# A change to a kernel

A Trainium2 kernel in raw Bass. Each change is traced through the code before it is run; then its result is given, and at the end why.

## The inputs

From the reference program:

~~~python
kernel_name = 'mk_hybrid_d1_jaxref_r8_621e21'
~~~

The reference program's inputs, by name, type and shape:

~~~text
L0_attn_a_q: float32 [4, 1024, 128]
L0_attn_a_w_qs: float32 [128, 1024]
L0_attn_a_w_ks: float32 [128, 1024]
L0_attn_a_w_vs: float32 [128, 1024]
L0_attn_a_w_rel_pos_k: float32 [192, 1024]
L0_attn_a_rel_embed_bias: float32 [1, 8, 1, 128]
L0_attn_a_rel_pos_bias: float32 [1, 8, 1, 128]
L0_attn_a_w_out: float32 [1024, 128]
L0_attn_a_b_out: float32 [128]
L0_attn_b_Wq: float32 [128, 128]
L0_attn_b_bq: float32 [128]
L0_attn_b_Wk: float32 [128, 8]
L0_attn_b_bk: float32 [8]
L0_attn_b_Wv: float32 [128, 8]
L0_attn_b_bv: float32 [8]
L0_attn_b_Wo: float32 [128, 128]
L0_attn_b_bo: float32 [128]
L0_ffn_Wg: float32 [8, 128]
L0_ffn_W1: float32 [8, 512, 128]
L0_ffn_b1: float32 [8, 512]
L0_ffn_Wo: float32 [128, 256]
L0_ffn_bo: float32 [128]
~~~

## The kernel

This version passes the check below. Parts that the changes do not touch are left out, as marked.

~~~python
import math
from contextlib import ExitStack
import numpy as np
import concourse.bass as bass
from concourse import mybir
from concourse.alu_op_type import AluOpType as ALU
F32 = mybir.dt.float32
F32R = mybir.dt.float32r
U32 = mybir.dt.uint32
I32 = mybir.dt.int32
ACT = mybir.ActivationFunctionType
AX = mybir.AxisListType.X
B, L, D = 4, 1024, 128
NT = B * L // 128
H, DK = 8, 128
NF = 96
E, FH = 8, 256
HB, DB = 16, 8
# ... lines 19 to 23 left out
AHEAD = 15
# ... lines 25 to 33 left out
PARTS = ((0, 1), (2,), (3,))
PT = [2 * L // 128 * len(p) + E - 1 for p in PARTS]
PG = [(t + 3) // 4 for t in PT]
PP = [(t + 1) // 2 for t in PT]
MT = PT[0] + 1
SC = float(DK) ** -0.5
SIGNALS = (
    "const b_masked w1_sub tab_cut m_const "
    "d_w d_tab d_tmask    d_late  d_bias d_wo  d_zero d_wb    d_out "
    "ln_t g_mm prod_mm u_mm ga_mm r_mm s_mm t_mm pv_mm out_mm "
    "m_rmm m_tr m_mm m_ftr m_pmm b_pmm b_vmm b_mmm b_nmt b_smm b_pvmm b_ot0 b_ot1 b_at b_omm "
    "ln_sd g_exp wg_hi ws_hi wc_hi tab_hi u_hi ga_hi xn_hi nat_hi "
# ... lines 46 to 52 stand in the diff
    return lambda b, bank: [("ln_stats", p, b), ("ln_total", p, b), ("ln_scale", p, b, 0), ("ln_turn", p, b, 0, bank),
                            ("ln_scale", p, b, 1), ("ln_turn", p, b, 1, bank)]
def gates(g, b):
    return [(u, g, b) for u in ("gt_logits", "gt_best", "gt_place", "gt_share", "gt_combine")]
def ln_rank(p, b):
    return LN_ORDER.index((p, b))
def at(counts, f, part):
    return sum(counts) * f + sum(counts[:part])
def place(f, b):
    part = [b in p for p in PARTS].index(True)
    return [("m_rank", f, b)] + ([("m_slot", f, part)] if b == PARTS[part][-1] else [])
def disp(f, part):
    return [("m_disp", f, n) for b in PARTS[part] for n in range(8 * b, 8 * b + 8)]
def plan_a():
    ln = splits(0)(0, 6)
# ... lines 68 to 87 left out
        for i, it in enumerate(splits(0)(b, 7) + [("x_bias", b)]):
            extra.setdefault(64 * b - 28 + 2 * i, []).append(it)
        for i, it in enumerate(splits(1)(b - 1, 7) + gates(0, b - 1) + place(0, b - 1)):
            extra.setdefault(64 * b + 6 + i, []).append(it)
    for b, part in ((2, 0), (3, 1)):
        for i, it in enumerate(disp(0, part) + [("m_bias", 0, c) for c in PARTS[part]]):
# ... lines 94 to 96 left out
    for s in range(NTI + 6):
# ... lines 98 to 131 left out
            p += [("tlow", pq, jb), ("pv", pq, ja)]
        p += extra.pop(s, [])
# ... lines 134 to 174 stand in the diff
    for i, m in enumerate(rest):
        r.append(m)
        upto = len(few) * (i + 1) // len(rest)
        r += few[at:upto]
        at = upto
    return r
def plan_b():
    def first(b):
        keys = [[("b_keys", b, half, q) for q in range(4)] for half in range(2)]
        return [("b_in", b, 4, 0), ("b_in", b, 4, 1), ("b_in2", b, 4, 0), ("b_in2", b, 4, 1)] + keys[0] + [
            ("b_in", b, 0, 0), ("b_in", b, 0, 1), ("b_in2", b, 0, 0), ("b_in2", b, 0, 1)] + keys[1] + [("b_vals", b)]
    def prepare(n):
        if n > 15:
            return []
        b, g = n // 4, n % 4
        m = [("b_max", b, g, I, q, part) for I in range(7, -1, -1) for q in range(4) for part in range(1 + I // 4)]
        q = [(u, b, g + 1, half) for u in ("b_in", "b_in2") for half in range(2)] if g < 3 else first(b + 1) if b + 1 < B else []
        return spread(m[:32], q) + m[32:]
    def chain(n):
        b, g = n // 4, n % 4
        m = prepare(n + 1)[:AHEAD]
        k = AHEAD // 3
        return m[:k] + [("b_shift", b, g)] + m[k:2 * k] + [("b_shift2", b, g, 0)] + m[2 * k:] + [("b_shift2", b, g, 1)]
# ... lines 198 to 203 left out
    def finish(n):
# ... lines 205 to 207 left out
        for ch in range(2):
            for J in range(4 * ch + 3, -1, -1):
# ... lines 210 to 212 left out
                pw = w
                prev = [("b_pv", b, g, ch, J)]
# ... lines 215 to 221 stand in the diff
               (3, 2): rows[19:22], (3, 3): rows[22:24]}
    for n in range(16):
# ... lines 224 to 231 left out
        for i, it in enumerate(rows_at.get((b, g), [])):
# ... lines 233 to 235 left out
        side = prepare(n + 1)[AHEAD:] + chain(n + 1) if n < 15 else []
# ... lines 237 to 242 left out
        half = len(side) // 2 if g == 1 else len(side)
        side = spread(side[:half], late, 9) + side[half:] if side else late
# ... lines 245 to 263 left out
class Program:
    def __init__(self, nc, dram):
        self.nc, self.dr = nc, dram
        self.ctx = ExitStack()
        with self.ctx as ctx:
            self.S = {n: ctx.enter_context(nc.semaphore(n)) for n in SIGNALS}
            self.d_x = [ctx.enter_context(nc.semaphore(f"d_x{b}")) for b in range(2)]
            self.d_rout = [ctx.enter_context(nc.semaphore(f"d_rout{i}")) for i in range(4)]
            self.d_rin = [ctx.enter_context(nc.semaphore(f"d_rin{i}")) for i in range(NSP)]
            self.d_copy = [ctx.enter_context(nc.semaphore(f"d_copy{i}")) for i in range(2)]
            self.d_spill = [ctx.enter_context(nc.semaphore(f"d_spill{i}")) for i in range(3)]
            self.d_fetch = [ctx.enter_context(nc.semaphore(f"d_fetch{i}")) for i in range(3)]
            self.d_w1 = [ctx.enter_context(nc.semaphore(f"d_w1_{k}")) for k in range(2)]
# ... lines 277 to 282 stand in the diff
            self.plans = plan_a(), plan_f(0, opening) + attention, plan_f(1, [])
            block = ctx.enter_context(nc.Block())
# ... lines 285 to 289 left out
    def memory(self):
        nc = self.nc
        keep = lambda n, s, d=F32: self.ctx.enter_context(nc.sbuf_tensor(n, s, d))
        self.ps = self.ctx.enter_context(nc.psum_tensor("ps", [128, 8, 512], F32))
        self.x = keep("x", [128, NT, 128])
        self.ident = keep("ident", [128, 128])
        self.iota, self.lowmask = keep("iota", [128, E]), keep("lowmask", [128, 2])
        self.xh, self.xl = keep("p_xh", [128, 2 * L], F32R), keep("p_xl", [128, 2 * L], F32R)
        self.xn = keep("p_xn", [128, 4, 128])
        self.st, self.mv = keep("p_st", [128, 8, 6]), keep("p_mv", [128, B + 1, 8, 2])
        self.ve, self.sd, self.rs = keep("p_ve", [128, 8]), keep("p_sd", [128, 8]), keep("p_rs", [128, B + 1, 8])
# ... lines 301 to 307 left out
        self.Wh, self.Wl = keep("w1h", [128, E, 512], F32R), keep("w1l", [128, E, 512], F32R)
# ... lines 309 to 318 left out
        self.sxh, self.sxl = sb("sxh", [128, 2, 512], F32R), sb("sxl", [128, 2, 512], F32R)
        self.xd = sb("xd", [128, 2, 128])
        self.fbo, self.upper, self.ones = sb("fbo", [128, 128]), sb("upper", [128, 128]), sb("ones", [128, 128])
        self.hot, self.both = sb("hot", [128, 2, NT, E]), sb("both", [128, 9, E])
# ... lines 323 to 325 left out
        self.tio, self.mapf, self.mapi = sb("tio", [128, MT]), sb("mapf", [128, MT]), sb("mapi", [128, 3, MT], I32)
        self.slf, self.slot = sb("slf", [128, 2, NT]), sb("slot", [128, 2, NT], U32)
        self.pw = sb("pw", [128, NT, 2])
        self.xsd = [nc.dram_tensor(f"xsd{i}", (PT[i] * 128, 128), F32, kind="Internal").ap() for i in range(3)]
# ... lines 330 to 354 left out
        self.bwh, self.bwl = sb("wh", [128, 6, 128], F32R), sb("wl", [128, 6, 128], F32R)
# ... lines 356 to 365 left out
        self.pst = self.P[:, 0:2, :].rearrange("p a n -> p (a n)")[:, 0:768].rearrange("p (k n) -> p k n", k=6)
        self.os_, self.brl = sb("os", [128, 2, 512]), sb("rl", [128, 2, 4, 4])
# ... lines 368 to 383 stand in the diff
        self.Q.reverse()
    def bottom_row(self, e, out, name, sem, cs):
        v = self.dr[name][:, cs]
        e.dma_start(out[0:127, :], bass.AP(v.tensor, v.offset, [[0, 127], [1, cs.stop - cs.start]])).then_inc(sem, 16)
        e.dma_start(out[127:128, :], v[1:2, :]).then_inc(sem, 16)
    def sync(self, e):
        S, dr = self.S, self.dr
# ... lines 391 to 400 left out
        e.dma_start(self.f0[:, :], bass.AP(dr["feat0"].tensor, 0, [[0, 128], [1, 96]])).then_inc(S["d_bias"], 16)
# ... lines 402 to 407 left out
        e.dma_start(self.bo[:, :], bass.AP(dr["bo_a"].tensor, 0, [[0, 128], [1, 128]])).then_inc(S["d_late"], 16)
        for u in self.plans[0]:
# ... lines 410 to 441 left out
            elif u[0] == "rin":
# ... lines 443 to 448 left out
                src = bass.AP(self.scr.tensor, (t % 4) * 128 * RW + 127, [[RW - 1, 128], [1, L]])
                e.dma_start(self.sp[:, t % NSP, :], src).then_inc(self.d_rin[t % NSP], 16)
        self.first_attention_done(e)
        for plan in self.plans[1:]:
            for u in plan:
                if u[0] == "m_load":
                    self.load_rows(e, u)
# ... lines 456 to 462 stand in the diff
                    e.dma_start(rows, self.gg[f][:, i % 4, 0:k, :]).then_inc(self.d_gs[i % 4], 16)
        xo = dr["out"].rearrange("(n p) d -> p n d", p=128)
        for b in range(B):
            e.wait_ge(S["m_out"], NT + 8 * b + 8)
            e.dma_start(xo[:, 8 * b:8 * b + 8, :], self.x[:, 8 * b:8 * b + 8, :]).then_inc(S["d_out"], 16)
        e.wait_ge(S["d_out"], 16 * B)
    def load_rows(self, e, u):
        S = self.S
# ... lines 471 to 478 stand in the diff
        e.dma_start(self.sx[:, i % 2, 0:k, :], rows).then_inc(self.d_xs[i % 2], 16)
    def first_attention_done(self, e):
        S = self.S
        e.wait_ge(S["x_add"], NQ)
        e.wait_ge(S["g_done"], B - 1)
        e.wait_ge(S["out_mm"], NQ)
        e.wait_ge(S["g_mm"], B - 1)
        e.wait_ge(S["g_exp"], B - 1)
        for t in range(NTI - 4, NTI):
            e.wait_ge(self.d_rout[t % 4], 16 * (t // 4 + 1))
    def gpsimd(self, e):
        S = self.S
        cond = dict(pattern=[[-1, 128]], channel_multiplier=1, base=0)
        e.memset(self.ident[:, :], 0.0).then_inc(S["const"], 1)
# ... lines 493 to 498 left out
        for k, n in enumerate((128, NFB)):
            e.wait_ge(S["tab_hi"], k + 1)
            e.tensor_scalar(self.raw[k], self.raw[k], self.tmask[0:n, 2 * k + 1:2 * k + 2], None, ALU.mult).then_inc(
# ... lines 502 to 504 left out
        for k in range(-1, E):
            if k > 0:
                e.wait_ge(S["w1_lo"], k)
# ... lines 508 to 517 left out
        for i, n0, n in ((0, 0, B * L), (0, B * L, PT[0] * 128 - B * L), (1, 0, PT[1] * 128), (2, 0, PT[2] * 128)):
            e.dma_start(self.xsd[i][n0:n0 + n, :], self.dr["q"][0:n, :]).then_inc(S["d_zero"], 16)
        e.wait_ge(S["w1_lo"], E + 1)
        e.dma_start(self.fbo[:, :], bass.AP(self.dr["bo_f"].tensor, 0, [[0, 128], [1, 128]])).then_inc(S["d_zero"], 16)
# ... lines 522 to 534 left out
        for u in self.plans[1]:
# ... lines 536 to 544 left out
            elif u[0] == "b_load":
# ... lines 546 to 549 left out
                e.dma_start(self.bvo[:, :], bass.AP(dr["bvo_b"].tensor, 0, [[0, 128], [1, 136]])).then_inc(S["d_wb"], 16)
# ... lines 551 to 554 left out
            elif u[0] == "b_zero":
                if u[1]:
                    e.wait_ge(S["m_ftr"], NT)
                    e.wait_ge(S["m_pmm"], NT)
# ... lines 559 to 561 left out
        for u in self.plans[2]:
            self.gpsimd_routed(e, u)
    def gpsimd_routed(self, e, u):
# ... lines 565 to 579 stand in the diff
            if n == 8 * PARTS[part][0]:
                end = at(PP, f, part + 1)
                for p in range(end - 4, end):
                    e.wait_ge(self.d_gs[p % 4], 16 * (p // 4 + 1))
            if i >= 3:
                e.wait_ge(S["m_sum"], i - 2)
            for k in range(2):
                e.indirect_dma_start(self.gb[f][:, i % 3, k, :], None, self.gsd[part],
                                     bass.IndirectOffsetOnAxis(self.slot[:, k, n:n + 1], 0)).then_inc(self.d_gath[i % 3], 16)
    def tensor(self, e):
        self.bank_free = {}
        self.expert = [e.alloc_register(f"expert{i}") for i in range(16)]
# ... lines 592 to 595 left out
    def tensor_side(self, e, u):
        S, ps, free = self.S, self.ps, self.bank_free
        if u[0] == "ln_turn":
            _, p, b, half, bank = u
            n = 2 * ln_rank(p, b) + half + 1
            if n == 1:
                e.wait_ge(S["const"], 2)
# ... lines 603 to 610 stand in the diff
            _, g, b = u
            n = 4 * g + b + 1
            if n == 1:
                e.wait_ge(S["wg_lo"], 1)
            e.wait_ge(S["xn_lo"], 2 * ln_rank(2 * g + 1, b) + 2)
            e.wait_ge(*free[7])
            for k in range(8):
                cs = slice(L * (b % 2) + 128 * k, L * (b % 2) + 128 * k + 128)
                i = mm3(e, ps[:, 7, 8 * k:8 * k + 8], self.xh[:, cs], self.xl[:, cs], self.wgh[:, :], self.wgl[:, :])
            i.then_inc(S["g_mm"], 1)
# ... lines 621 to 626 stand in the diff
            _, f, b = u
            r = B * f + b + 1
            if r == 1:
                e.wait_ge(S["m_const"], 4)
            e.wait_ge(S["m_hot"], r)
# ... lines 632 to 638 left out
        elif u[0] == "m_turn":
            _, f, part, g, bank = u
            i = at(PG, f, part) + g
            e.wait_ge(self.d_xs[i % 2], 16 * (i // 2 + 1))
            e.wait_ge(*free[bank])
            for k in range(min(4, PT[part] - 4 * g)):
                m = e.transpose(ps[:, bank, 128 * k:128 * k + 128], self.sx[:, i % 2, k, :], self.ident[:, :])
# ... lines 646 to 668 stand in the diff
            e.wait_ge(S["m_sum"], i + 1)
            e.wait_ge(*free[bank])
            for k in range(2):
                m = e.transpose(ps[:, bank, 128 * k:128 * k + 128], self.acc[f][:, i % 2, 128 * k:128 * k + 128], self.ident[:, :])
            m.then_inc(S["m_ftr"], 1)
            free[bank] = S["m_tlo"], i + 1
        elif u[0] == "m_proj":
            _, f, n, bank = u
            i = NT * f + n
            e.wait_ge(S["m_tlo"], i + 1)
            if i == 0:
                e.wait_ge(S["w1_lo"], E + 1)
            e.wait_ge(*free[bank])
            yb = ps[:, bank, 0:128]
            for k in range(2):
                cs = slice(128 * k, 128 * k + 128)
                e.matmul(yb, self.th[f][:, i % 2, cs], self.oh[:, k, :], start=k == 0, stop=False)
                e.matmul(yb, self.th[f][:, i % 2, cs], self.ol[:, k, :], start=False, stop=False)
                m = e.matmul(yb, self.tl[f][:, i % 2, cs], self.oh[:, k, :], start=False, stop=k == 1)
            m.then_inc(S["m_pmm"], 1)
            free[bank] = S["m_out"], i + 1
    def tensor_attention_a(self, e):
        S, ps, free = self.S, self.ps, self.bank_free
        xh, xl, ident = self.xh, self.xl, self.ident
        for u in self.plans[0]:
            if u[0] in ("ln_turn", "gt_logits") or u[0][0:2] == "m_":
                self.tensor_side(e, u)
            elif u[0] == "prod":
                _, h, bank = u
                k = lambda w, i: w[:, 128 * i:128 * i + 128]
                wh, wl = self.wsh, self.wsl
# ... lines 700 to 704 left out
                mm3(e, ps[:, bank, 384:512], k(wh, 3), k(wl, 3), k(wh, 4), k(wl, 4)).then_inc(S["prod_mm"], 1)
                free[bank] = S["wc_lo"], h + 1
            elif u[0] in ("u", "g"):
                qd, bank = u[1], u[-1]
                hc, half = qd // 2, qd % 2
                b, slot = hc // H, hc % 3
                cols = slice(L * (b % 2) + 512 * half, L * (b % 2) + 512 * half + 512)
                c0 = 0 if u[0] == "g" else 128 + 128 * u[2]
                wh, wl = self.wc[:, slot, 0, c0:c0 + 128], self.wc[:, slot, 1, c0:c0 + 128]
                if u[0] == "u" and u[2] == 0 and half == 0:
                    if b:
                        e.wait_ge(self.d_fetch[slot], 16 * ((hc - H) // 3 + 1))
                    else:
                        e.wait_ge(S["wc_lo"], hc + 1)
                if u[0] == "u" and u[2] == 0 and hc % H == 0:
                    e.wait_ge(S["xn_lo"], 2 * ln_rank(0, b) + half + 1)
# ... lines 721 to 729 left out
            elif u[0] == "r":
# ... lines 731 to 733 left out
                base, turn, c0 = 896 - 128 * I, 128 * I + 128, 384 * k
# ... lines 735 to 749 left out
            elif u[0] == "s":
# ... lines 751 to 760 left out
                for k in range(2):
                    cs = slice(L * (b % 2) + 512 * k, L * (b % 2) + 512 * k + 512)
# ... lines 763 to 774 left out
            elif u[0] == "pv":
                _, qd, j = u
                slot, b = (8 * qd + j) % 3, qd // 16
# ... lines 778 to 786 left out
                e.matmul(OB, self.natl[:, s, j, :], self.Ph[:, slot, :], start=False, stop=j == 7).then_inc(S["pv_mm"], 1)
            elif u[0] == "out":
                _, qd, bank = u
                slot = qd // 2 % 3
                e.wait_ge(S["o_lo"], qd + 1)
                e.wait_ge(*free[bank])
                for k in range(4):
                    cs = slice(128 * k, 128 * k + 128)
# ... lines 795 to 798 left out
        free[2] = free[3] = S["s_add"], NTI
        free[4] = free[5] = S["p_lo"], 8 * NQ
        free[6] = S["o_lo"], NQ
    def tensor_attention_b(self, e):
        S, ps, free = self.S, self.ps, self.bank_free
        xh, xl, ident = self.xh, self.xl, self.ident
        nin = nmax = nst = nsh = ndiag = 0
        group_masks = {}
        for u in self.plans[1]:
            if u[0] == "b_in":
                _, b, g, half = u
                cs = slice(L * (b % 2) + 512 * half, L * (b % 2) + 512 * half + 512)
                if nin == 0:
                    e.wait_ge(S["b_wlo"], 2)
                    e.wait_ge(S["b_init"], 4)
                if g == 4:
                    e.wait_ge(S["xn_lo"], 2 * ln_rank(2, b) + half + 1)
                e.wait_ge(*free[7])
                nin += 1
                mm3(e, ps[:, 7, :], self.bwh[:, g, :], self.bwl[:, g, :], xh[:, cs], xl[:, cs]).then_inc(S["b_pmm"], 1)
                free[7] = S["b_y"], nin
            elif u[0] == "b_vals":
                b = u[1]
                e.wait_ge(*free[7])
                for j in range(8):
                    cs = slice(L * (b % 2) + 128 * j, L * (b % 2) + 128 * j + 128)
# ... lines 825 to 827 left out
            elif u[0] == "b_max":
# ... lines 829 to 831 left out
                if I == 7 and q == 0 and part == 0:
                    e.wait_ge(S["b_y2"], 10 * b + 4 + 2 * g)
# ... lines 834 to 896 left out
            elif u[0] == "b_out2":
                _, b, half = u
                e.wait_ge(*free[7])
                for k in range(4):
                    cs = slice(128 * k, 128 * k + 128)
# ... lines 902 to 911 left out
    def scalar_side(self, e, u):
        S, ps = self.S, self.ps
        if u[0] == "ln_total":
            e.wait_ge(S["ln_var"], ln_rank(u[1], u[2]) + 1)
            e.activation(self.sd[:, :], self.ve[:, :], ACT.Sqrt).then_inc(S["ln_sd"], 1)
        elif u[0] == "ln_turn":
            _, p, b, half, bank = u
            cs = slice(L * (b % 2) + 512 * half, L * (b % 2) + 512 * half + 512)
            e.wait_ge(S["ln_t"], 2 * ln_rank(p, b) + half + 1)
# ... lines 921 to 924 left out
            e.activation(self.xh[:, cs], ps[:, bank, :], ACT.Copy).then_inc(S["xn_hi"], 1)
            if p == 0:
                if b >= 2:
                    e.wait_ge(S["pv_mm"], 128 * (b - 1))
                e.activation(self.nath[:, b % 2, 4 * half:4 * half + 4, :], self.xn[:, :, :], ACT.Copy).then_inc(S["nat_hi"], 1)
# ... lines 930 to 934 left out
        elif u[0] == "m_turn":
            _, f, part, g, bank = u
# ... lines 937 to 951 stand in the diff
            e.wait_ge(self.d_gath[i % 3], 32 * (i // 3 + 1))
            if i >= 2:
                e.wait_ge(S["m_ftr"], i - 1)
            e.activation(self.acc[f][:, i % 2, :], self.gb[f][:, i % 3, 0, :], ACT.Copy,
                         scale=self.pw[:, n, 0:1]).then_inc(S["m_wsum"], 1)
        elif u[0] == "m_fin":
            _, f, n, bank = u
            i = NT * f + n
            e.wait_ge(S["m_ftr"], i + 1)
# ... lines 961 to 970 stand in the diff
            e.wait_ge(S["prod_mm"], h)
        e.wait_ge(S["w_mixed"], h + 1)
        e.activation(self.wsh[:, :], self.wx[:, :], ACT.Copy).then_inc(S["ws_hi"], 1)
    def scalar_attention_a(self, e):
        S, ps = self.S, self.ps
        xin = self.dr["q"].rearrange("(n p) d -> p n d", p=128)
        for u in self.plans[0]:
            if u[0] in ("ln_total", "ln_turn", "gt_place") or u[0][0:2] == "m_":
                self.scalar_side(e, u)
            elif u[0] == "x_load":
                ns = slice(8 * u[1], 8 * u[1] + 8)
                e.dma_start(self.x[:, ns, :], xin[:, ns, :]).then_inc(self.d_x[1], 16)
# ... lines 983 to 985 left out
            elif u[0] == "w1":
                k = u[1]
                if k < E:
                    e.wait_ge(S["w1_sub"], k + 1)
                    e.activation(self.Wh[:, k, :], self.w1st[:, k % 2, :], ACT.Copy).then_inc(S["w1_hi"], 1)
# ... lines 991 to 1006 left out
            elif u[0] == "u":
                _, qd, side, bank = u
                e.wait_ge(S["u_mm"], 2 * qd + side + 1)
                e.activation(self.ua[:, qd % 2, side, :], ps[:, bank, :], ACT.Copy).then_inc(S["u_hi"], 1)
# ... lines 1011 to 1038 left out
                if qd:
                    e.wait_ge(S["out_mm"], qd)
                e.activation(self.osh[:, :], ps[:, 6, :], ACT.Copy).then_inc(S["o_hi"], 1)
# ... lines 1042 to 1048 stand in the diff
                e.activation(self.bwh[:, :, :], self.pst, ACT.Copy).then_inc(S["b_whi"], 1)
                e.wait_ge(S["d_wb"], 64)
                e.activation(self.bvh[:, :], self.wvst[:, :], ACT.Copy).then_inc(S["b_whi"], 1)
            elif u[0] == "b_in":
                g, k = u[2], nin % 2
                e.wait_ge(S["b_pmm"], nin + 1)
                if nin >= 2:
                    e.wait_ge(S["b_y2"], nin - 1)
                e.activation(self.y[:, k, :], ps[:, 7, :], ACT.Identity, bias=self.bq[:, g:g + 1],
                             scale=DB ** -0.5 if g < 4 else 1.0).then_inc(S["b_y"], 1)
# ... lines 1059 to 1061 left out
            elif u[0] == "b_keys":
# ... lines 1063 to 1065 left out
                if q == 0:
                    e.wait_ge(S["b_y2"], 10 * b + half + 1)
# ... lines 1068 to 1072 left out
            elif u[0] == "b_s":
# ... lines 1074 to 1079 left out
                elif nst == 1:
                    e.wait_ge(S["b_wlo"], 1)
# ... lines 1082 to 1100 left out
    def step(self, i):
        i.then_inc(self.S["dve_step"], 1)
        self.steps += 1
    def vector_side(self, e, u):
        S, ps, x = self.S, self.ps, self.x
        if u[0] == "ln_stats":
# ... lines 1107 to 1111 left out
            elif p == 2:
                e.wait_ge(S["m_out"], 8 * b + 8)
# ... lines 1114 to 1118 left out
        elif u[0] == "ln_total":
            mv = self.mv[:, (u[2] + 1) * (u[1] % 2), :, :]
# ... lines 1121 to 1125 left out
            e.tensor_scalar(self.ve[:, :], mv[:, :, 1], EPS_LN, None, ALU.add).then_inc(S["ln_var"], 1)
        elif u[0] == "ln_scale":
            _, p, b, half = u
            n, at_ = ln_rank(p, b), (b + 1) * (p % 2)
            mv, rs = self.mv[:, at_, :, :], self.rs[:, at_, :]
            if half == 0:
                e.wait_ge(S["ln_sd"], n + 1)
                self.step(e.reciprocal(rs, self.sd[:, :]))
                e.wait_ge(S["dve_step"], self.steps)
# ... lines 1135 to 1148 stand in the diff
            cs = slice(L * (b % 2) + 512 * half, L * (b % 2) + 512 * half + 512)
            e.wait_ge(S["xn_hi"], 2 * ln_rank(p, b) + half + 1)
            e.tensor_tensor(self.xl[:, cs], ps[:, bank, :], self.xh[:, cs].bitcast(F32), ALU.subtract).then_inc(S["xn_lo"], 1)
            if p == 0:
                ks = slice(4 * half, 4 * half + 4)
                e.wait_ge(S["nat_hi"], 2 * b + half + 1)
                e.tensor_tensor(self.natl[:, b % 2, ks, :], self.xn[:, :, :], self.nath[:, b % 2, ks, :].bitcast(F32),
# ... lines 1156 to 1192 left out
        elif u[0] == "gt_combine":
            _, g, b = u
            r, ns = 4 * g + b, slice(8 * b, 8 * b + 8)
            e.wait_ge(S["dve_step"], self.steps)
            if r == 0:
                e.wait_ge(S["const"], 3)
                e.wait_ge(S["w1_lo"], E + 1)
# ... lines 1200 to 1203 left out
            if g:
                e.wait_ge(S["m_sum"], NT)
# ... lines 1206 to 1210 left out
            e.tensor_tensor(self.csum[:, ns], self.pv2[:, :, 0], self.pv2[:, :, 1], ALU.add).then_inc(S["g_done"], 1)
            e.wait_ge(S["dve_step"], self.steps)
            e.tensor_tensor(self.both[:, 0:8, :], self.hot[:, 0, ns, :], self.hot[:, 1, ns, :], ALU.add).then_inc(S["m_hot"], 1)
        else:
            self.vector_routed(e, u)
    def vector_routed(self, e, u):
        S, ps, x = self.S, self.ps, self.x
        if u[0] == "m_rank":
            _, f, b = u
            e.wait_ge(S["m_rmm"], B * f + b + 1)
            e.tensor_copy(self.rk[:, b, :], ps[:, 7, 0:72]).then_inc(S["m_rk"], 1)
        elif u[0] == "m_slot":
            _, f, part = u
            tmp, le, bs = self.tmp, self.le, PARTS[part]
            n0, nb, nt = 8 * bs[0], len(bs), 8 * len(bs)
            ns = slice(n0, n0 + nt)
# ... lines 1227 to 1230 left out
            e.wait_ge(S["m_rk"], B * f + bs[-1] + 1)
# ... lines 1232 to 1246 left out
            self.step(e.tensor_tensor(self.base[:, :], self.ends[:, :], self.tiles[:, :], ALU.subtract))
            past = tmp[:, 0:8 * MT].rearrange("p (t e) -> p t e", e=E)
            self.step(e.tensor_tensor(past, over(self.ends[:, :], (0, MT), (1, E)), over(self.tio[:, :], (1, MT), (0, E)), ALU.is_le))
            e.wait_ge(S["dve_step"], self.steps)
            for b in bs:
                r = self.rk[:, b, 0:64].rearrange("p (n e) -> p n e", e=E)
                e.scalar_tensor_tensor(r, over(self.base[:, :], (0, 8), (1, E)), 128.0, r, ALU.mult, ALU.add)
# ... lines 1254 to 1260 stand in the diff
                for b in bs:
                    c0 = 8 * nt * k + 64 * (b - bs[0])
                    i = e.tensor_tensor(tmp[:, c0:c0 + 64].rearrange("p (n e) -> p n e", e=E), self.hot[:, k, 8 * b:8 * b + 8, :],
                                        self.rk[:, b, 0:64].rearrange("p (n e) -> p n e", e=E), ALU.mult)
            self.step(i)
# ... lines 1266 to 1275 stand in the diff
                            ALU.subtract, ALU.mult).then_inc(S["m_xd"], 1)
        elif u[0] == "m_bias":
# ... lines 1278 to 1284 stand in the diff
        elif u[0] == "m_turn":
            _, f, part, g, bank = u
            i, w = at(PG, f, part) + g, 128 * min(4, PT[part] - 4 * g)
            e.wait_ge(S["m_xhi"], i + 1)
# ... lines 1289 to 1301 stand in the diff
            e.wait_ge(S["m_wsum"], i + 1)
            acc = self.acc[f][:, i % 2, :]
            e.scalar_tensor_tensor(acc, self.gb[f][:, i % 3, 1, :], self.pw[:, n, 1:2], acc, ALU.mult, ALU.add).then_inc(S["m_sum"], 1)
        elif u[0] == "m_fin":
            _, f, n, bank = u
            i = NT * f + n
            e.wait_ge(S["m_thi"], i + 1)
            e.tensor_tensor(self.tl[f][:, i % 2, :], ps[:, bank, 0:FH], self.th[f][:, i % 2, :].bitcast(F32),
                            ALU.subtract).then_inc(S["m_tlo"], 1)
        elif u[0] == "m_proj":
            _, f, n, bank = u
            e.wait_ge(S["dve_step"], self.steps)
            e.wait_ge(S["m_pmm"], NT * f + n + 1)
            e.tensor_tensor(x[:, n, :], ps[:, bank, 0:128], x[:, n, :], ALU.add).then_inc(S["m_out"], 1)
    def vector_weights(self, e, h):
        S = self.S
        wst, gst, wx, z = self.wst, self.gst, self.wx, self.wx[:, 640:896].rearrange("p (a f) -> p a f", a=2)
        e.wait_ge(S["d_w"], 80 * (h + 1))
        if h:
# ... lines 1321 to 1323 left out
        for k in range(2):
            e.tensor_scalar(wx[:, 128 * k:128 * k + 127], wst[:, 0, 0:127], wst[:, 0, 127:128], SC, ALU.subtract, ALU.mult)
# ... lines 1326 to 1342 left out
    def vector_attention_a(self, e):
        S, ps, x = self.S, self.ps, self.x
        for u in self.plans[0]:
            if u[0][0:3] in ("ln_", "gt_") or u[0][0:2] == "m_":
                self.vector_side(e, u)
            elif u[0] == "x_bias":
# ... lines 1349 to 1352 left out
                e.tensor_tensor(xs, xs, over(self.bo[:, :], (0, 8), (1, 128)), ALU.add).then_inc(S["x_bias"], 1)
# ... lines 1354 to 1358 left out
            elif u[0] == "w1":
                k = u[1]
                if k < E:
                    e.wait_ge(S["w1_hi"], k + 1)
                    e.tensor_tensor(self.Wl[:, k, :], self.w1st[:, k % 2, :], self.Wh[:, k, :].bitcast(F32),
                                    ALU.subtract).then_inc(S["w1_lo"], 1)
                else:
                    e.wait_ge(S["w1_hi"], E + 1)
                    e.tensor_tensor(self.ol[:, :, :].rearrange("p k d -> p (k d)"), self.w1st[:, k % 2, 0:256],
                                    self.oh[:, :, :].rearrange("p k d -> p (k d)").bitcast(F32),
                                    ALU.subtract).then_inc(S["w1_lo"], 1)
# ... lines 1370 to 1382 left out
            elif u[0] == "u":
                _, qd, side, bank = u
# ... lines 1385 to 1436 left out
        S, ps, x = self.S, self.ps, self.x
# ... lines 1438 to 1442 left out
                e.tensor_tensor(self.bwl[:, :, :], self.pst, self.bwh[:, :, :].bitcast(F32), ALU.subtract).then_inc(S["b_wlo"], 1)
                e.wait_ge(S["b_whi"], 2)
                e.tensor_tensor(self.bvl[:, :], self.wvst[:, :], self.bvh[:, :].bitcast(F32), ALU.subtract).then_inc(S["b_wlo"], 1)
                e.wait_ge(S["d_wb"], 64)
                e.tensor_scalar(self.bq[:, 0:4], self.bq[:, 0:4], DB ** -0.5, None, ALU.mult).then_inc(S["b_init"], 1)
# ... lines 1448 to 1557 left out
def features():
# ... lines 1559 to 1569 left out
    ln = (log_gamma(conc) - (conc * np.log(rate)).astype(f)).astype(f)
    pr = (np.exp((lu - ln).astype(f)) + f(1e-8)).astype(f)
    return np.concatenate([fe, fc, pr / pr.max(-1, keepdims=True)], -1).astype(f)
def kernel(**inputs):
# ... lines 1574 to 1584 left out
    def rows(w):
# ... lines 1586 to 1622 left out
~~~

## The check

Each version is built for the chip and then run in the instruction-level simulator with its race detector on. The run must end, and the outputs must be finite and agree with the reference within bounds. A version can fail by a data race, a semaphore race, a deadlock, NaN or inf, wrong values, a read of memory that it has not written, or a refusal by the build. The simulator fills memory that was never written with NaN and refuses most reads of bytes that still belong to an earlier tile.

## Change 1, to the kernel above

~~~diff
--- before.py
+++ after.py
@@ -46,7 +46,7 @@
     "r_act p_exp p_hi o_hi m_xhi m_sig m_wsum m_thi w1_hi  b_whi  b_y b_yh b_keys b_exp b_os b_ahi "
     "dve_step ln_var ln_xn xn_lo nat_lo wg_diff wg_lo w_mixed ws_lo wc_lo tab_lo x_bias "
     "u_lo ga_lo o_lo r_dve s_add p_lo x_add g_lg g_sub g_done "
-    "m_hot m_rk m_map m_xd m_xlo m_gate m_sum m_tlo m_out w1_lo  b_wlo  b_init b_y2 b_vals b_max "
+    "m_hot m_rk m_map m_xd m_slot m_xlo m_gate m_sum m_tlo m_out w1_lo  b_wlo  b_init b_y2 b_vals b_max "
     "b_nm b_q2 b_ao0 b_ao1 b_alo b_out "
 ).split()
 def splits(p):
@@ -134,41 +134,43 @@
     return p + [u for s in sorted(extra) for u in extra[s]]
 def plan_f(f, more):
     groups = [(part, g) for part in range(3) for g in range(PG[part])]
-    side = {0: [("b_load",)] if f == 0 else [("m_bias", 1, 2)]}
-    ln = splits(2 * f + 1)(B - 1, 7)
-    for i, it in zip((1, 2, 3, 5, 6, 8), ln):
-        side.setdefault(i, []).append(it)
-    for i, it in enumerate(gates(f, B - 1) + [None] + place(f, B - 1) + disp(f, 2) + [("m_bias", f, B - 1)]):
-        side.setdefault(10 + i, []).append(it)
+    side = {i: its for i, its in enumerate(
+        [[("ln_stats", 2 * f + 1, B - 1)], [("ln_total", 2 * f + 1, B - 1)], [("ln_scale", 2 * f + 1, B - 1, 0)],
+         [("ln_turn", 2 * f + 1, B - 1, 0, 7), ("ln_scale", 2 * f + 1, B - 1, 1)], [("ln_turn", 2 * f + 1, B - 1, 1, 7)]]
+        + [[u] for u in gates(f, B - 1) + place(f, B - 1)])}
+    side[max(side)] += disp(f, 2)
     if f == 0:
-        side.setdefault(30, []).append(("b_zero", 0))
-        side.setdefault(34, []).append(("b_prepare",))
-    last = [sum(PT[:part + 1]) - 1 for part in range(3)]
+        side[0] = [("b_load",), ("b_zero", 0)] + side[0]
+        side.setdefault(14, []).append(("b_prepare",))
+    else:
+        side.setdefault(14, []).append(("m_bias", 1, 2))
+    last = [sum(PP[:part + 1]) - 1 for part in range(3)]
     for part in range(2):
         side.setdefault(last[part], []).extend(("m_gath", f, n) for b in PARTS[part] for n in range(8 * b, 8 * b + 8))
-    back = [[u for u in (("m_sum", f, n), ("m_fin", f, n - 1, 5 + (n - 1) % 2), ("m_proj", f, n - 2, 7)) if 0 <= u[2] < NT]
-            for n in range(NT + 2)]
-    first, every = last[0] + 9, 2.6
-    p, i, nb = [("m_turn", f, 0, 0, 4), ("m_load", f, 0, 2)], 0, 0
+    def back(n, fin, proj):
+        return [u for u in (("m_sum", f, n), ("m_fin", f, n - 1, fin), ("m_proj", f, n - 2, proj)) if 0 <= u[2] < NT]
+    first, every = last[0] + 5, 1.1
+    p, j, nb, early = [("m_turn", f, 0, 0, 6), ("m_load", f, 0, 2)], 0, 0, list(more[:6])
     for k, (part, g) in enumerate(groups):
-        for t in range(4 * g, min(4 * g + 4, PT[part])):
-            p.append(("m_mm", f, part, t, i % 4))
-            if t % 2 or t == PT[part] - 1:
-                p.append(("m_store", f, part, t // 2))
-            if t % 4 == 1 and k + 1 < len(groups):
-                p.append(("m_turn", f, *groups[k + 1], 4))
-                if k + 3 < len(groups):
-                    p.append(("m_load", f, *groups[k + 3]))
-            p += [u for u in side.pop(i, []) if u]
-            if i >= first + every * nb:
-                p += back[nb]
+        if k + 1 < len(groups):
+            p.append(("m_turn", f, *groups[k + 1], 6))
+            if k + 3 < len(groups):
+                p.append(("m_load", f, *groups[k + 3]))
+        for n in range(2 * g, min(2 * g + 2, PP[part])):
+            p += [("m_mm", f, part, n, 2 * (j % 3 if j < first else j % 2)), ("m_store", f, part, n)]
+            p += side.pop(j, [])
+            if j >= first + every * nb:
+                p += back(nb, 7 - 3 * (nb % 2), 5)
                 nb += 1
-            i += 1
+            if nb > 10 and early:
+                p.append(early.pop(0))
+            j += 1
     p += [("m_gath", f, n) for n in range(8 * B - 8, 8 * B)]
-    rest = [u for its in back[nb:] for u in its]
+    rest = [u for n in range(nb, NT + 2) for u in back(n, 3 + n % 2, 5)]
+    rest.insert(len(rest) // 2, ("m_bias", f, B - 1))
     if f == 0:
         rest.append(("b_zero", 1))
-    return p + (spread(more, rest) if more else rest)
+    return p + (spread(early + more[6:], rest) if more else rest)
 def spread(many, few, start=0):
     r, at = list(many[:start]), 0
     rest = many[start:]
@@ -215,7 +217,7 @@
                 if J == 0:
                     prev.append(("b_norm", b, g, ch))
         return r, prev, price
-    opening = splits(2)(0, 7) + first(0) + prepare(0) + chain(0)
+    opening = splits(2)(0, 6) + first(0) + prepare(0) + chain(0)
     out, late, tail = [], [("xb_bias", 0)], []
     rows = disp(1, 0) + disp(1, 1)
     rows_at = {(2, 1): rows[0:4], (2, 2): rows[4:8], (2, 3): rows[8:12], (3, 0): rows[12:16], (3, 1): rows[16:19],
@@ -277,6 +279,7 @@
             self.memory()
             self.d_scat = [ctx.enter_context(nc.semaphore(f"d_scat{i}")) for i in range(2)]
             self.d_xs = [ctx.enter_context(nc.semaphore(f"d_xs{i}")) for i in range(2)]
+            self.d_scat_last = ctx.enter_context(nc.semaphore("d_scat_last"))
             self.d_gs = [ctx.enter_context(nc.semaphore(f"d_gs{i}")) for i in range(4)]
             self.d_gath = [ctx.enter_context(nc.semaphore(f"d_gath{i}")) for i in range(3)]
             opening, attention = plan_b()
@@ -368,16 +371,17 @@
         self.ao = sb("ao", [128, 2, 8, 128])
         self.ah, self.al = sb("ah", [128, 2, 512], F32R), sb("al", [128, 2, 512], F32R)
         self.K, self.Q = [], []
-        self.gg, self.sig, self.gb, self.acc, self.th, self.tl = [], [], [], [], [], []
+        self.gg, self.sig, self.gb, self.acc, self.th, self.tl, self.xn8 = [], [], [], [], [], [], []
         for f in range(2):
             with ExitStack() as c:
                 buf = lambda n, s, d=F32: c.enter_context(nc.sbuf_tensor(f"m_{n}{f}", s, d))
                 self.gg.append(buf("gg", [128, 4, 2, FH]))
-                self.sig.append(buf("sig", [128, 4, FH]))
+                self.sig.append(buf("sig", [128, 3, 2, FH]))
                 self.gb.append(buf("gb", [128, 3, 2, FH]))
                 self.acc.append(buf("acc", [128, 2, FH]))
                 self.th.append(buf("th", [128, 2, FH], F32R))
                 self.tl.append(buf("tl", [128, 2, FH], F32R))
+                self.xn8.append(buf("xn", [128, 8, 128]))
             self.K.append(sb(f"K{1 - f}", [128, 4, L], F32R))
             self.Q.append(sb(f"Q{1 - f}", [128, 4, L], F32R))
         self.K.reverse()
@@ -456,7 +460,7 @@
                 elif u[0] == "m_store":
                     _, f, part, n = u
                     i, k = at(PP, f, part) + n, min(2, PT[part] - 2 * n)
-                    e.wait_ge(S["m_gate"], at(PT, f, part) + 2 * n + k)
+                    e.wait_ge(S["m_gate"], i + 1)
                     if f and part == 0 and n == 0:
                         e.wait_ge(S["m_sum"], NT)
                     rows = self.gsd[part][256 * n:256 * n + 128 * k, :].rearrange("(k p) d -> p k d", p=128)
@@ -471,8 +475,11 @@
         _, f, part, g = u
         i, k = at(PG, f, part) + g, min(4, PT[part] - 4 * g)
         if g == 0:
-            for s in range(2):
-                e.wait_ge(self.d_scat[s], 16 * (NT * f + 8 * PARTS[part][-1] + 8))
+            if part == 2:
+                e.wait_ge(self.d_scat_last, 256 * (f + 1))
+            else:
+                for s in range(2):
+                    e.wait_ge(self.d_scat[s], 16 * (24 * f + 8 * PARTS[part][-1] + 8))
         if i >= 2:
             e.wait_ge(S["m_tr"], i - 1)
         rows = self.xsd[part][512 * g:512 * g + 128 * k, :].rearrange("(k p) d -> p k d", p=128)
@@ -565,15 +572,22 @@
         S = self.S
         if u[0] == "m_disp":
             _, f, n = u
-            i, part = NT * f + n, [n // 8 in p for p in PARTS].index(True)
-            e.wait_ge(S["m_xd"], i + 1)
+            i, part = 24 * f + n, [n // 8 in p for p in PARTS].index(True)
             if i == 0:
                 e.wait_ge(S["d_zero"], 80)
-            if f and n == 8 * PARTS[part][0]:
-                e.wait_ge(S["m_tr"], at(PG, 0, part + 1))
+            if n == 8 * PARTS[part][0]:
+                e.wait_ge(S["m_slot"], 3 * f + part + 1)
+                if f:
+                    e.wait_ge(S["m_tr"], at(PG, 0, part + 1))
+            if part == 2:
+                rows, sem = self.xn8[f][:, n - 24, :], self.d_scat_last
+                e.wait_ge(S["ln_xn"], 2 * ln_rank(2 * f + 1, B - 1) + 2)
+            else:
+                rows, sem = self.xd[:, i % 2, :], self.d_scat[i % 2]
+                e.wait_ge(S["m_xd"], i + 1)
             for k in range(2):
-                e.indirect_dma_start(self.xsd[part], bass.IndirectOffsetOnAxis(self.slot[:, k, n:n + 1], 0),
-                                     self.xd[:, i % 2, :], None).then_inc(self.d_scat[i % 2], 16)
+                e.indirect_dma_start(self.xsd[part], bass.IndirectOffsetOnAxis(self.slot[:, k, n:n + 1], 0), rows,
+                                     None).then_inc(sem, 16)
         elif u[0] == "m_gath":
             _, f, n = u
             i, part = NT * f + n, [n // 8 in p for p in PARTS].index(True)
@@ -603,8 +617,9 @@
             e.wait_ge(S["ln_xn"], n)
             if bank in free:
                 e.wait_ge(*free[bank])
+            xn = self.rows_of(p, b, half)
             for k in range(4):
-                i = e.transpose(ps[:, bank, 128 * k:128 * k + 128], self.xn[:, k, :], self.ident[:, :])
+                i = e.transpose(ps[:, bank, 128 * k:128 * k + 128], xn[:, k, :], self.ident[:, :])
             i.then_inc(S["ln_t"], 1)
             free[bank] = S["xn_lo"], n
         elif u[0] == "gt_logits":
@@ -621,6 +636,8 @@
             free[7] = S["g_lg"], n
         else:
             self.tensor_routed(e, u)
+    def rows_of(self, p, b, half):
+        return self.xn8[p // 2][:, 4 * half:4 * half + 4, :] if p % 2 and b == B - 1 else self.xn[:, :, :]
     def tensor_routed(self, e, u):
         S, ps, free = self.S, self.ps, self.bank_free
         if u[0] == "m_rank":
@@ -646,23 +663,26 @@
             m.then_inc(S["m_tr"], 1)
             free[bank] = S["m_xlo"], i + 1
         elif u[0] == "m_mm":
-            _, f, part, t, bank = u
-            i, s = at(PT, f, part) + t, (at(PG, f, part) + t // 4) % 2
-            if t == 0:
+            _, f, part, n, bank = u
+            i, s = at(PP, f, part) + n, (at(PG, f, part) + n // 2) % 2
+            if n == 0:
                 e.wait_ge(S["m_map"], 3 * f + part + 1)
                 e.wait_ge(S["w1_lo"], E)
-            if t % 8 == 0:
-                n = min(8, PT[part] - t)
-                e.load(self.expert[t % 16:t % 16 + n], self.mapi[0:1, part, t:t + n])
-            if t % 4 == 0:
-                e.wait_ge(S["m_xlo"], at(PG, f, part) + t // 4 + 1)
-            e.wait_ge(*free[bank])
-            k, cs, hb = e.snap(self.expert[t % 16], min_val=0, max_val=E - 1), slice(128 * (t % 4), 128 * (t % 4) + 128), ps[:, bank, :]
-            wh, wl = (w[:, bass.ds(k, 1), :].rearrange("p k n -> p (k n)") for w in (self.Wh, self.Wl))
-            e.matmul(hb, self.sxh[:, s, cs], wh, start=True, stop=False)
-            e.matmul(hb, self.sxh[:, s, cs], wl, start=False, stop=False)
-            e.matmul(hb, self.sxl[:, s, cs], wh, start=False, stop=True).then_inc(S["m_mm"], 1)
-            free[bank] = S["m_gate"], i + 1
+            if n % 4 == 0:
+                t, m = 2 * n, min(8, PT[part] - 2 * n)
+                e.load(self.expert[t % 16:t % 16 + m], self.mapi[0:1, part, t:t + m])
+            if n % 2 == 0:
+                e.wait_ge(S["m_xlo"], at(PG, f, part) + n // 2 + 1)
+            for t in range(2 * n, min(2 * n + 2, PT[part])):
+                hb, cs = ps[:, bank + t % 2, :], slice(128 * (t % 4), 128 * (t % 4) + 128)
+                e.wait_ge(*free[bank + t % 2])
+                k = e.snap(self.expert[t % 16], min_val=0, max_val=E - 1)
+                wh, wl = (w[:, bass.ds(k, 1), :].rearrange("p k n -> p (k n)") for w in (self.Wh, self.Wl))
+                e.matmul(hb, self.sxh[:, s, cs], wh, start=True, stop=False)
+                e.matmul(hb, self.sxh[:, s, cs], wl, start=False, stop=False)
+                m = e.matmul(hb, self.sxl[:, s, cs], wh, start=False, stop=True)
+                free[bank + t % 2] = S["m_gate"], i + 1
+            m.then_inc(S["m_mm"], 1)
         elif u[0] == "m_fin":
             _, f, n, bank = u
             i = NT * f + n
@@ -937,15 +957,17 @@
             i, w = at(PG, f, part) + g, 128 * min(4, PT[part] - 4 * g)
             e.wait_ge(S["m_tr"], i + 1)
             if i >= 2:
-                e.wait_ge(S["m_mm"], self.tiles_until(i - 2))
+                e.wait_ge(S["m_mm"], self.pairs_until(i - 2))
             e.activation(self.sxh[:, i % 2, 0:w], ps[:, bank, 0:w], ACT.Copy).then_inc(S["m_xhi"], 1)
         elif u[0] == "m_mm":
-            _, f, part, t, bank = u
-            i = at(PT, f, part) + t
+            _, f, part, n, bank = u
+            i, k = at(PP, f, part) + n, min(2, PT[part] - 2 * n)
+            if i == 0:
+                self.first_attention_done(e)
             e.wait_ge(S["m_mm"], i + 1)
-            if i >= 4:
-                e.wait_ge(S["m_gate"], i - 3)
-            e.activation(self.sig[f][:, i % 4, :], ps[:, bank, FH:512], ACT.Tanh, scale=0.5).then_inc(S["m_sig"], 1)
+            if i >= 3:
+                e.wait_ge(S["m_gate"], i - 2)
+            e.activation(self.sig[f][:, i % 3, 0:k, :], ps[:, bank:bank + k, FH:512], ACT.Tanh, scale=0.5).then_inc(S["m_sig"], 1)
         elif u[0] == "m_sum":
             _, f, n = u
             i = NT * f + n
@@ -961,10 +983,10 @@
             if i >= 2:
                 e.wait_ge(S["m_pmm"], i - 1)
             e.activation(self.th[f][:, i % 2, :], ps[:, bank, 0:FH], ACT.Copy).then_inc(S["m_thi"], 1)
-    def tiles_until(self, group):
+    def pairs_until(self, group):
         f, g = divmod(group, sum(PG))
         part = [g < sum(PG[:p + 1]) for p in range(3)].index(True)
-        return at(PT, f, part) + min(4 * (g - sum(PG[:part])) + 4, PT[part])
+        return at(PP, f, part) + min(2 * (g - sum(PG[:part])) + 2, PP[part])
     def scalar_weights(self, e, h):
         S = self.S
         if h:
@@ -1042,7 +1064,6 @@
     def scalar_attention_b(self, e):
         S, ps = self.S, self.ps
         nin = nst = 0
-        self.first_attention_done(e)
         for u in self.plans[1]:
             if u[0] == "b_prepare":
                 e.wait_ge(S["d_wb"], 64)
@@ -1135,14 +1156,15 @@
             if 2 * n + half:
                 e.wait_ge(S["ln_t"], 2 * n + half)
                 e.wait_ge(S["nat_lo"], 2 * sum(ln_rank(0, i) < n for i in range(B)) + (half if p == 0 else 0))
+            xn = self.rows_of(p, b, half)
             for k in range(4):
                 m = 4 * half + k
-                i = e.tensor_scalar(self.xn[:, k, :], x[:, 8 * b + m, :], mv[:, m, 0:1], rs[:, m:m + 1],
+                i = e.tensor_scalar(xn[:, k, :], x[:, 8 * b + m, :], mv[:, m, 0:1], rs[:, m:m + 1],
                                     ALU.subtract, ALU.mult)
             if p != 2:
                 self.step(i)
                 e.wait_ge(S["dve_step"], self.steps)
-                i = e.memset(self.xn[:, :, 127:128], 1.0)
+                i = e.memset(xn[:, :, 127:128], 1.0)
             i.then_inc(S["ln_xn"], 1)
         elif u[0] == "ln_turn":
             _, p, b, half, bank = u
@@ -1254,7 +1276,7 @@
             self.step(e.reduce_sum(self.mapf[:, :], past, axis=AX))
             e.wait_ge(S["dve_step"], self.steps)
             if f:
-                e.wait_ge(S["m_mm"], at(PT, f, 0))
+                e.wait_ge(S["m_mm"], at(PP, f, 0))
                 e.wait_ge(S["m_sum"], NT * f)
             e.tensor_scalar(self.mapi[:, part, :], self.mapf[:, :], float(E - 1), None, ALU.min).then_inc(S["m_map"], 1)
             for k in range(2):
@@ -1266,10 +1288,12 @@
             e.wait_ge(S["dve_step"], self.steps)
             self.step(e.reduce_sum(self.slf[:, :, ns], tmp[:, 0:16 * nt].rearrange("p (k n e) -> p k n e", k=2, e=E), axis=AX))
             e.wait_ge(S["dve_step"], self.steps)
-            self.step(e.tensor_copy(self.slot[:, :, ns], self.slf[:, :, ns]))
+            e.tensor_copy(self.slot[:, :, ns], self.slf[:, :, ns]).then_inc(S["m_slot"], 1)
         elif u[0] == "m_disp":
             _, f, n = u
-            i, b = NT * f + n, n // 8
+            i, b = 24 * f + n, n // 8
+            if b == B - 1:
+                return
             if i >= 2:
                 e.wait_ge(self.d_scat[i % 2], 32 * (i // 2))
             e.tensor_scalar(self.xd[:, i % 2, 0:127], x[:, n, 0:127], self.mv[:, 1 + b, n % 8, 0:1], self.rs[:, 1 + b, n % 8:n % 8 + 1],
@@ -1278,7 +1302,10 @@
             _, f, b = u
             if f == 0 and b == 0:
                 e.wait_ge(S["d_zero"], 80)
-            e.wait_ge(S["m_xd"], NT * f + 8 * b + 8)
+            if b < B - 1:
+                e.wait_ge(S["m_xd"], 24 * f + 8 * b + 8)
+            else:
+                e.wait_ge(S["ln_xn"], 2 * ln_rank(2 * f + 1, b) + 2)
             for n in range(8 * b, 8 * b + 8):
                 i = e.scalar_tensor_tensor(x[:, n, :], self.fbo[:, :], self.csum[:, n:n + 1], x[:, n, :], ALU.mult, ALU.add)
             self.step(i)
@@ -1289,13 +1316,13 @@
             e.tensor_tensor(self.sxl[:, i % 2, 0:w], ps[:, bank, 0:w], self.sxh[:, i % 2, 0:w].bitcast(F32),
                             ALU.subtract).then_inc(S["m_xlo"], 1)
         elif u[0] == "m_mm":
-            _, f, part, t, bank = u
-            i, p = at(PT, f, part) + t, at(PP, f, part) + t // 2
+            _, f, part, n, bank = u
+            i, k = at(PP, f, part) + n, min(2, PT[part] - 2 * n)
             e.wait_ge(S["m_sig"], i + 1)
-            if t % 2 == 0 and p >= 4:
-                e.wait_ge(self.d_gs[p % 4], 16 * (p // 4))
-            e.scalar_tensor_tensor(self.gg[f][:, p % 4, t % 2, :], self.sig[f][:, i % 4, :], 1.0, ps[:, bank, 0:FH], ALU.add,
-                                   ALU.mult).then_inc(S["m_gate"], 1)
+            if i >= 4:
+                e.wait_ge(self.d_gs[i % 4], 16 * (i // 4))
+            e.scalar_tensor_tensor(self.gg[f][:, i % 4, 0:k, :], self.sig[f][:, i % 3, 0:k, :], 1.0, ps[:, bank:bank + k, 0:FH],
+                                   ALU.add, ALU.mult).then_inc(S["m_gate"], 1)
         elif u[0] == "m_sum":
             _, f, n = u
             i = NT * f + n
~~~

### Trace

1. Hunks in order.
- SIGNALS gains `m_slot`.
- `plan_f` is rebuilt around tile pairs: new `side`, `last`, `back`, bank choices, `early` and `m_bias` places.
- `opening` uses bank 6 for `splits(2)`.
- New semaphore `d_scat_last`.
- `sig` becomes [3,2,FH] and `xn8` is added per f.
- `m_store` waits per pair, and `load_rows` waits `d_scat_last` for part 2.
- gpsimd `m_disp` takes part 2 rows from `xn8`.
- `rows_of` picks `xn8` or `xn` in `ln_turn` and `ln_scale`.
- `m_mm` on tensor, scalar and vector handles two PSUM banks. `tiles_until` becomes `pairs_until`.
- Scalar `first_attention_done` moves to the first `m_mm`.
- `m_slot` counts its copy, the `m_mm` wait uses PP, and vector `m_disp` skips batch 3.
- `m_bias` waits `ln_xn` for batch 3.

2. Space. Per partition, the scoped buffers are gg 8192, sig 6144, gb 6144, acc 2048, th 2048, tl 2048, xn 4096: 30720 bytes. They were 24576. `K` plus `Q`, allocated over the same place after the stack closes, take 32768. The new buffers stay inside that footprint.

3. Constants. PT = 23, 15, 15; PG = 6, 4, 4; PP = 12, 8, 8, so 28 pairs per f. `last` = 11, 19, 27; `first` = 16. `side` has 5 + 5 + 2 = 12 entries; `disp(f, 2)` joins j=11, followed there by the part 0 gathers.

4. Can `xn8[0]` be written while the first attention still uses those bytes? Vector writes it in `ln_scale` at j=2. Its own `m_mm` at j=0 waits `e.wait_ge(S["m_sig"], i + 1)`, and scalar reaches that increment only after `if i == 0: self.first_attention_done(e)`. Vector therefore inherits those waits. Scalar's earlier units write `sxh`, allocated in the same run as `xd` and `hot`, which plan A already uses. Closed.

5. `b_zero` 0 moves to j=0 on gpsimd, writing `K[0]`. It follows `b_load`, which already headed this plan and loads later-phase buffers. The guarding waits before or in `b_load` are in lines left out; no printed line shows one missing.

6. `xn8` readers. Transposes wait `ln_xn` at n. Scatter waits `2 * ln_rank(2 * f + 1, B - 1) + 2`, both halves, and that increment sits on the column-127 memset, itself behind a `dve_step` wait. The part 2 load waits 256*(f+1) = 8 rows × 2 × 16. For f=1, scatters at n=24 wait `m_tr` of all 14 f=0 groups, so they follow the f=0 load and cannot feed its wait. Reuse as `Q[1]` comes after f=0's gathers, which follow that load; the printed opening handles batch 0 only.

7. For f=1, `xn8[1]` lies over `Q[0]`. Vector writes it after `m_sig` 29, which follows `m_mm` 29, which follows every attention B matmul on the tensor queue. The Trainium skill says matmuls start and complete in program order. Closed.

8. Scatter counts. Vector increments `m_xd` for n<24 only, 24 per f, and i = 24f+n on both sides. `load_rows`: part 0 waits 16*16 = 256 = 8 rows × 32 on each semaphore; part 1 waits 384 = 12 × 32. At f=1, n=0, vector waits 32*12 = 384. All agree. `m_slot` values: parts 0, 1, 2 wait 1, 2, 3, then 4, 5, 6, in the order of the copies. Rewriting `slot` for f=1 follows `m_sum` 32, after all f=0 gathers.

9. `m_mm` pairs. j=0,1,2 use banks 0-1, 2-3, 4-5; j=15 uses 0-1; j=16 uses 0-1 again and waits `free` = `m_gate` 16. Each bank waits its own `free` before writing. Each accumulation starts in its own bank. At n=11 of part 0, t=22 alone, so k=1 and scalar and vector read one bank. The name `m` is the load count, then the last matmul, which carries the increment. Loads: n=0,4,8 give t=0,8,16 with 8, 8, 7 registers; t=16 lands in slot 0, matching `t % 16`. Scalar and vector never meet on a bank, because vector waits `m_sig` and tensor waits `m_gate`. The Trainium skill's advanced details say TRN2 allows one instruction to read several PSUM banks. Only one tensor input of the gate is PSUM.

10. Rings. sig slot i%3 waits `m_gate` i-2: i=3 waits 1, which covers pair 0. gg i=4 waits `d_gs[0]` 16; i=28 waits 112, seven stores. `m_store` waits `m_gate` i+1. `pairs_until(0)` = 2, `pairs_until(5)` = 12, `pairs_until(6)` = 14. Turn 2 is queued after pairs 0 and 1 on every engine, so no cycle. Load k+3 waits `m_tr` k+2, supplied by turn k+1, placed just before.

11. Deadlock around gathers? At j=11 gpsimd issues the part 2 scatters, then gathers; gather 3 stalls for `m_sum` 1. The part 2 load enters at k=7, before j=14, and needs only the scatters ahead of that stall. `back` runs at j=16, 18, 19, ..., 27, so nb=11 at the end, with `m_sum` 0 to 10 and `m_proj` 0 to 8 placed. Gathers 0 to 15 depend on stores 8 to 11, already queued. Nothing in those pairs needs a later gpsimd unit.

12. `early`: at j=27, nb=11, the first of six layer-norm units enters. It waits `m_out` 8; nine projections precede it. The rest follow in order through `spread`. In `rest`, `m_fin` uses banks 3 and 4 and `m_proj` bank 5, all through `free`. `b_max`'s bank handling is left out.

13. `m_bias(f, 3)` goes at index 33 of 66. The preceding units reach n=21, so `m_proj` 19 is the latest; no row from 24 up has been projected. Later projections wait `dve_step`. Batch 3's output waits `m_out` 64, after the bias. `m_bias(1, 2)` at j=14 waits `m_xd` 48, equal to 24+24, before any batch 2 projection.

14. f=1 map reuse waits `m_mm` `at(PP, 1, 0)` = 28, matching the new count.

15. Forecast: no fault is found in the printed lines. The riskiest access is vector's write of `xn8[0]` over first-attention memory, closed by `m_sig` behind scalar's `first_attention_done`. The remaining doubt is in omitted lines, chiefly the guard of the earlier `b_zero` and the banks of `b_max`. A pass is expected.

Verdict before the run: it passes the check (chance of passing: 82 in 100).

### Result

The version passed the check. It also gave the right result on a Trainium2 chip.

## Why change 1 passed

A near version failed with a data race:

~~~text
PsumBankConflict: PSUM bank conflict (core 0): PE WRITE(ps) and the earlier DVE READ(ps) both use PSUM bank 7, partitions 0-31, and nothing orders them: the earlier instruction is DVE instruction #2540 and engine PE is only synchronized with DVE instructions through #2539.
Prior Instruction I-35951 : DVE TensorTensor wait:S[m_pmm]>=1 out=[dt.float32@x_set:[[4096, 128], [1, 128]]] in=[dt.float32@ps_set+3840:[[4096, 128], [1, 128]], dt.float32@x_set:[[4096, 128], [1, 128]]] op=AluOpType.add  update:S[m_out]++1
[cut]
~~~

From that version to this one (the hunks that bear on the fault; 3 others are left out):

~~~diff
--- before.py
+++ after.py
@@ -158,8 +158,8 @@
                 p.append(("m_load", f, *groups[k + 3]))
         for n in range(2 * g, min(2 * g + 2, PP[part])):
-            p += [("m_mm", f, part, n, 2 * (j % 3)), ("m_store", f, part, n)]
+            p += [("m_mm", f, part, n, 2 * (j % 3 if j < first else j % 2)), ("m_store", f, part, n)]
             p += side.pop(j, [])
             if j >= first + every * nb:
-                p += back(nb, 7, ("7p", 256))
+                p += back(nb, 7 - 3 * (nb % 2), 5)
                 nb += 1
             if nb > 10 and early:
@@ -694,11 +694,11 @@
             free[bank] = S["m_tlo"], i + 1
         elif u[0] == "m_proj":
-            _, f, n, bank, c0 = u
+            _, f, n, bank = u
             i = NT * f + n
             e.wait_ge(S["m_tlo"], i + 1)
             if i == 0:
                 e.wait_ge(S["w1_lo"], E + 1)
-            e.wait_ge(*(free[bank] if bank in free else free[7]))
-            yb = ps[:, 7 if bank == "7p" else bank, c0:c0 + 128]
+            e.wait_ge(*free[bank])
+            yb = ps[:, bank, 0:128]
             for k in range(2):
                 cs = slice(128 * k, 128 * k + 128)
@@ -1338,8 +1337,8 @@
                             ALU.subtract).then_inc(S["m_tlo"], 1)
         elif u[0] == "m_proj":
-            _, f, n, bank, c0 = u
+            _, f, n, bank = u
             e.wait_ge(S["dve_step"], self.steps)
             e.wait_ge(S["m_pmm"], NT * f + n + 1)
-            e.tensor_tensor(x[:, n, :], ps[:, 7 if bank == "7p" else bank, c0:c0 + 128], x[:, n, :], ALU.add).then_inc(S["m_out"], 1)
+            e.tensor_tensor(x[:, n, :], ps[:, bank, 0:128], x[:, n, :], ALU.add).then_inc(S["m_out"], 1)
     def vector_weights(self, e, h):
         S = self.S
~~~

PSUM sharing in `plan_f` was the easiest place to break. From `first` (24) on, pairs use `2 * (j % 3 if j < first else j % 2)`, so banks 0 to 3. `back(nb, 7 - 3 * (nb % 2), 5)` puts `m_fin` on bank 7 or 4 and every `m_proj` on 5; `m_turn` keeps 6. Each unit waits and sets `free[bank]` under the real bank's key, so the next write of bank 5 waits `S["m_out"], i + 1`.

The near version called `back(nb, 7, ("7p", 256))`. Projection and `m_fin` shared bank 7, but the projection's release was kept under `free["7p"]`. The message's DVE add reads `ps_set+3840`, which is 7 × 512 + 256: the projection block in bank 7. Its wait, `m_pmm` 1, marks the first projection. The PE writer is cut; likely it is the next `m_fin` transpose, which waits `free[7]`, that is `m_tlo` of the preceding `m_fin`, the DVE unit before that add. This fits PE synchronized through #2539 and not #2540.

The message gives the deciding rule: two engines on one bank and the same partitions need an order, even at disjoint columns. The Trainium skill's PSUM page agrees, guarding by bank × quadrant rather than by address.

The trace in hindsight. The forecast was right. Step 3's constants are false: `2 * L // 128 * len(p) + E - 1` gives PT = 39, 23, 23, so PG = 10, 6, 6, PP = 20, 12, 12 (44 pairs per f), `last` = 19, 31, 43 and `first` = 24. The part 0 gathers therefore come at j=19, not j=11. Numbers taken from these constants are false in later steps too: the 14 groups of step 6 are 22, the 29 of step 7 is 45, and the 28 of step 14 is 44. In step 9, j=16 uses banks 2-3, and the lone last tile of part 0 is t=38 at n=19. In step 11, the gathers of part 0 wait on stores 16 to 19, the part 2 load enters at k=13, and nb ends at 18. In step 12, the six early units enter at j=35 to 40, inside the loop. In step 13, the index is 22 of 45 and `m_proj` 22 is the latest before the bias. The order that each of these steps argues for still holds with the true counts. Step 9 (pairs drop to banks 0 to 3, though at j=24 and not at j=16, each bank waiting its own `free`) and step 12 (`m_proj` on bank 5 through `free`) carry the real reason. Neither sets out the steady calls, with `m_fin` on 7 or 4 beside `m_proj` on 5, and step 15 names `xn8[0]` as the riskiest access instead.

Step 5's "writing `K[0]`" and its guards rest on left-out lines, as does `b_max`'s bank handling in step 12. The pass settles both doubts for the simulator's check; the chip run gave the right result.

To carry over. When a change lets two kinds of unit share a PSUM bank at different columns, check that both wait and release under one key for that bank, since disjoint columns do not order a PE write after a DVE read.
